# A change to a kernel

A Trainium2 kernel in raw Bass. Each change is traced through the code before it is run; then its result is given, and at the end why.

## The kernel

This version passes the check below. Parts that the changes do not touch are left out, as marked.

~~~python
import concourse.bass as bass
from concourse import mybir
from contextlib import ExitStack, contextmanager
F32 = mybir.dt.float32
F32R = mybir.dt.float32r
U8 = mybir.dt.uint8
ALU = mybir.AluOpType
ACT = mybir.ActivationFunctionType
AX = mybir.AxisListType
class Chain:
    def __init__(self, eng, sem):
        self.eng, self.sem, self.base, self.n = eng, sem, 1, 0
    def link(self, ins):
        self.n += 1
        ins.then_inc(self.sem, 1)
        self.eng.wait_ge(self.sem, self.base + self.n)
# ... lines 17 to 24 left out
def perceiver_attention(nc, ctx_rows, x_in, keep_mask, ln_x_g, ln_x_b, ln_l_g, ln_l_b, wq, wkv, wout,
                        ln_o_g, ln_o_b, gate, x_out):
    B, M, D = x_in.shape
    N = ctx_rows.shape[1]
    P = 128
    HD = 64
# ... lines 31 to 33 left out
    KD = D // P
# ... lines 35 to 39 left out
    KT = (KEYS + P - 1) // P
# ... lines 41 to 44 left out
    HB = B // 2
# ... lines 46 to 49 left out
    QP = PAIRS // 2
    HM = HB * M
    with ExitStack() as ctx:
        def sb(name, shape, dt=F32, where=ctx):
            return where.enter_context(nc.sbuf_tensor("a_" + name, shape, dt))
        def ps(name, shape):
            return ctx.enter_context(nc.psum_tensor("a_" + name, shape, F32))
        def sem(name):
            return nc.alloc_semaphore("a_" + name)
# ... lines 59 to 95 left out
        tanh_g = sb("tanh_g", [P, 1])
# ... lines 97 to 120 left out
        w_loaded = [sem(f"w_loaded{n}") for n in range(2 * KD)]
        w_hi_done = sem("w_hi_done")
        w_lo_done = sem("w_lo_done")
        wq_loaded = sem("wq_loaded")
# ... lines 125 to 129 left out
        const_done = sem("const_done")
        zero_v = sem("zero_v")
        tanh_done = sem("tanh_done")
# ... lines 133 to 176 left out
        NEXT = [0, 0, 0, 0, 0, 0, 2, 2]
        PREP = [0, 0, 0, 2, 2, 2, 0, 0]
        P_FROM = [sum(PREP[:hp]) for hp in range(PAIRS)]
        def extras(i, hp):
            own = OWN if i else FIRST_OWN
            first = 2 * KT - sum(own[hp:])
            vs = [("v", i, v) for v in range(first, first + own[hp])]
            if i + 1 < B:
                first = sum(NEXT[:hp])
# ... lines 186 to 232 left out
        def _(sp):
# ... lines 234 to 245 left out
            def load_weights(n):
                k, half = n % KD, n // KD
# ... lines 248 to 307 left out
        def _(pool):
# ... lines 309 to 332 left out
        def _(act):
# ... lines 334 to 353 left out
            def values(i, v):
                half, t = divmod(v, KT)
# ... lines 356 to 374 left out
            def exponent(n, x):
                act.wait_ge(max_done, 2 * n + x + 1)
                nc.scalar.activation(probs[0:M, x, 0:KEYS], probs[0:M, x, 0:KEYS], ACT.Exp, scale=-1.0,
                                     bias=neg_max[0:M, x:x + 1], accum_out=row_sum[0:M, x:x + 1]).then_inc(exp_done, 1)
# ... lines 379 to 392 left out
            for u in range(2 * KD):
                h, k = divmod(u, KD)
                act.wait_ge(l_tr_done, u + 1)
                nc.scalar.activation(lat_t[:, k, HM * h:HM * h + HM], l_bank(u)[:, 0:HM], ACT.Identity, scale=gain_l[:, k:k + 1],
                                     bias=bias_l[:, k:k + 1]).then_inc(lat_t_done, 1)
# ... lines 398 to 437 left out
        def _(pe):
            def three(out, hi_l, lo_l, hi_r, lo_r, first, last):
                nc.tensor.matmul(out, hi_l, hi_r, start=first, stop=False)
                nc.tensor.matmul(out, hi_l, lo_r, start=False, stop=False)
                return nc.tensor.matmul(out, lo_l, hi_r, start=False, stop=last)
# ... lines 443 to 463 left out
            def values(i, v):
                half, t = divmod(v, KT)
# ... lines 466 to 517 left out
            def attend(n):
                i, hp = divmod(n, PAIRS)
                half = hp // QP
# ... lines 521 to 610 left out
        def _(dve):
# ... lines 612 to 630 left out
            def normalise(tiles):
                for t in tiles:
                    n = CROWS[t]
                    nc.vector.tensor_scalar(rows[0:n, t, :], rows[0:n, t, :], mean_var[0:n, t, 0:1], rstd[0:n, t:t + 1],
                                            ALU.subtract, ALU.mult).then_inc(norm_done, 1)
# ... lines 636 to 645 left out
            def queries(u):
# ... lines 647 to 649 left out
                nc.vector.scalar_tensor_tensor(qs_lo[:, :, m, :], src, SCALE, qs_hi[:, :, m, :].bitcast(F32), ALU.mult, ALU.subtract).then_inc(q_lo_done, 1)
            def keys(n, part):
                c, w = PART[part]
                dve.wait_ge(k_hi_done, 2 * n + part + 1)
                nc.vector.tensor_tensor(k_lo[:, c:c + w], kv_bank("k", n, part)[:, 0:w], k_hi[:, c:c + w].bitcast(F32),
                                        ALU.subtract).then_inc(kv_sem("k", n, part), 1)
# ... lines 656 to 689 left out
            def finish(i):
# ... lines 691 to 695 left out
                nc.vector.scalar_tensor_tensor(tail[0:M, :], tail[0:M, :], tanh_g[0:M, 0:1], res[0:M, :], ALU.mult, ALU.add).then_inc(x_done, 1)
            def weights(n):
                dve.wait_ge(w_hi_done, n + 1)
                hi, lo = ((wk_hi, wk_lo), (wv_hi, wv_lo))[n // KD]
                nc.vector.tensor_tensor(lo[:, n % KD, :], stage[n % KD], hi[:, n % KD, :].bitcast(F32), ALU.subtract).then_inc(w_lo_done, 1)
            def low_latents(h):
                for k in range(KD):
                    dve.wait_ge(lt_hi_done, KD * h + k + 1)
                    at = (slice(0, P), slice(HB * h, HB * h + HB), k)
                    nc.vector.tensor_tensor(lt_lo[at], lat_t[:, k, HM * h:HM * h + HM].rearrange("p (b q) -> p b q", q=M), lt_hi[at].bitcast(F32),
                                            ALU.subtract).then_inc(lt_lo_done, 1)
# ... lines 707 to 720 left out
            for b in range(B):
                nc.vector.tensor_scalar(lat[0:M, b, :], lat[0:M, b, :], l_mean_var[0:M, b, 0:1], l_rstd[0:M, b:b + 1],
                                        ALU.subtract, ALU.mult).then_inc(l_norm_done, 1)
            dve.wait_ge(const_done, 2)
# ... lines 725 to 744 left out
            dve.wait_ge(tanh_done, 1)
            dve.wait_ge(o_gain_loaded, 48)
            dve.wait_ge(const_done, 5)
# ... lines 748 to 792 left out
def three(nc, out, left_hi, left_lo, right_hi, right_lo, start, stop):
    nc.tensor.matmul(out, left_hi, right_hi, start=start, stop=False)
    nc.tensor.matmul(out, left_hi, right_lo, start=False, stop=False)
    return nc.tensor.matmul(out, left_lo, right_hi, start=False, stop=stop)
TOP = 2
# ... lines 798 to 801 left out
class ExpertTensors:
    def __init__(self, nc, name, ctx, B, D, E, core, last):
        P = 128
        KD, FG = D // P, HIDDEN // E
        def sb(n, shape, dt=F32, where=ctx):
            return where.enter_context(nc.sbuf_tensor(f"{name}_{n}", shape, dt))
# ... lines 808 to 812 left out
        self.y_got = self.x_res = None
        if last:
            with ExitStack() as back:
                self.y_got = sb("y_got", [P, B, TOP, D], where=back)
# ... lines 817 to 819 left out
def gated_experts(nc, name, x_in, router_t, router_bias, pieces, gate, gates, y_pairs, x_out, core, tensors=None, ahead=None):
    B, M, D = x_in.shape
    P = 128
    T = B * M
    HB = B // 2
    KD = D // P
# ... lines 826 to 834 left out
    RING = 4
# ... lines 836 to 840 left out
    with ExitStack() as ctx:
        def sb(n, shape, dt=F32, where=ctx):
            return where.enter_context(nc.sbuf_tensor(f"{name}_{n}", shape, dt))
        def sem(n):
            return nc.alloc_semaphore(f"{name}_{n}")
# ... lines 846 to 848 left out
        x_tok, y_got, x_res = tensors.x_tok, tensors.y_got, tensors.x_res
# ... lines 850 to 857 left out
        tanh_g = sb("tanh_g", [P, 1])
# ... lines 859 to 881 left out
        before, starts_of = (cut(E, E) for _ in range(2))
# ... lines 883 to 905 left out
        x_loaded = [sem(f"x_loaded{n}") for n in range(B // 2)]
        c_loaded = sem("c_loaded")
# ... lines 908 to 910 left out
        y_loaded = [sem(f"y_loaded{b}") for b in range(B)]
        x_again = sem("x_again")
        x_stored = sem("x_stored")
        const_done = sem("const_done")
        tanh_done = sem("tanh_done")
# ... lines 916 to 932 left out
        def both(n):
            return [sem(f"{n}_{q}") for q in range(2)]
# ... lines 935 to 941 left out
        SIZE = (CORE, TAIL)
# ... lines 943 to 953 left out
        def wait_low(eng, q, g, c):
            eng.wait_ge((wlo_pool, wlo_dve)[by_dve(g, c)][q], LOW0 + low_count[g, c])
# ... lines 956 to 967 left out
        def _(sp):
            for n in range(B // 2):
                sp.dma_start(x_tok[0:M, 2 * n:2 * n + 2, :], x_in[2 * n:2 * n + 2].rearrange("b p d -> p b d")).then_inc(x_loaded[n], 16)
            def load(q, n):
                g, c = divmod(n, PIECES)
                if n >= RING:
                    wait_low(sp, q, *divmod(n - RING, PIECES))
                elif q:
                    wait_low(sp, 0, G - 1, PIECES - RING + n)
                sp.dma_start(raw[:, n % RING, :], pieces[g, c, :, :]).then_inc(raw_loaded[n % RING][q], 16)
            sp.dma_start(r_t, router_t.rearrange("(k p) e -> p k e", p=P), allow_slow_non_contiguous=True).then_inc(c_loaded, 16)
            sp.dma_start(tanh_g[:, :], gate.to_broadcast([P, 1])).then_inc(c_loaded, 16)
            if router_bias is not None:
                sp.dma_start(r_bias[0:M, :], router_bias.rearrange("(a e) -> a e", a=1).to_broadcast([M, E])).then_inc(c_loaded, 16)
            def load_again():
                if x_out is not None:
                    sp.dma_start(x_res[0:M, :, :], x_in.rearrange("b p d -> p b d")).then_inc(x_again, 16)
# ... lines 985 to 1000 left out
            for b in range(B):
                first = 1 + TOP * M * b
                sp.dma_start(y_got[0:M, b, :, :], y_pairs[first:first + TOP * M, :].rearrange("(m k) d -> m k d", k=TOP)).then_inc(y_loaded[b], 16)
# ... lines 1004 to 1008 left out
        def _(pool):
            for q in range(2):
                pool.sem_inc(wlo_pool[q], LOW0)
            nc.gpsimd.memset(ident[:, :], 0.0).then_inc(const_done, 1)
            nc.gpsimd.memset(earlier, 1.0).then_inc(const_done, 1)
            nc.gpsimd.memset(ones, 1.0).then_inc(const_done, 1)
            nc.gpsimd.memset(eps, EPS).then_inc(const_done, 1)
            nc.gpsimd.memset(table[:, :], 0.0).then_inc(const_done, 1)
            nc.gpsimd.memset(before, 1.0).then_inc(const_done, 1)
            for n in range(4):
                nc.gpsimd.memset(sums[n][:, 0:HB, :], 0.0).then_inc(const_done, 1)
            pool.wait_ge(const_done, 10)
            nc.gpsimd.affine_select(out=ident[:, :], in_=ident[:, :], compare_op=ALU.not_equal, fill=1.0, base=0,
                                    pattern=[[-1, P]], channel_multiplier=1).then_inc(const_done, 1)
            nc.gpsimd.affine_select(out=earlier, in_=earlier, compare_op=ALU.is_gt, fill=0.0, base=0,
                                    pattern=[[1, P]], channel_multiplier=-1).then_inc(const_done, 1)
            nc.gpsimd.affine_select(out=before, in_=before, compare_op=ALU.is_gt, fill=0.0, base=0,
                                    pattern=[[1, E], [-1, E]], channel_multiplier=0).then_inc(const_done, 1)
            def low_weights(q, first, end):
                for n in range(first, end):
                    g, c = divmod(n, PIECES)
                    if not by_dve(g, c):
                        pool.wait_ge(whi_done[q], n + 1)
                        nc.gpsimd.tensor_tensor(split_dst(wab_lo, wy_lo, c), raw[:, n % RING, :],
                                                split_dst(wab_hi, wy_hi, c).bitcast(F32), ALU.subtract).then_inc(wlo_pool[q], 1)
# ... lines 1034 to 1058 left out
        def _(act):
            act.wait_ge(c_loaded, 16 * (2 if router_bias is None else 3))
            nc.scalar.activation(tanh_g[:, :], tanh_g[:, :], ACT.Tanh).then_inc(tanh_done, 1)
            act.wait_ge(const_done, 10)
            def split(q, g, c):
                n = PIECES * g + c
                act.wait_ge(raw_loaded[n % RING][q], 16 * (n // RING + 1))
                nc.scalar.activation(split_dst(wab_hi, wy_hi, c), raw[:, n % RING, :], ACT.Copy).then_inc(whi_done[q], 1)
            def deviations(h):
                b = slice(HB * h, HB * h + HB)
                act.wait_ge(var_done, h + 1)
                nc.scalar.activation(std[0:M, b], mean_var[0:M, b, 1], ACT.Sqrt, bias=eps[0:M, :]).then_inc(std_done, 1)
            def move_batch(b):
                act.wait_ge(tr_done, b + 1)
                nc.scalar.activation(xn_t[:, :, M * b:M * b + M], banks[:, TURN + b % 4, :].rearrange("p (k q) -> p k q", q=P)[:, :, 0:M],
                                     ACT.Copy).then_inc(xn_done, 1)
# ... lines 1075 to 1082 left out
            def move_tokens(q, s):
                act.wait_ge(st_ready[q], s + 1)
                nc.scalar.activation(x_hi[:, s, :, :], token_bank(s).rearrange("p (k q) -> p k q", q=P), ACT.Copy).then_inc(xhi_done[q], 1)
            def high_hidden(q, g, s):
                act.wait_ge(t_ready[q], SIZE[q] * g + s + 1)
                nc.scalar.activation(ht_hi[:, s, :, :], banks[:, HT_T + s % 2, 0:FG].rearrange("p (f t) -> p f t", t=P),
                                     ACT.Copy).then_inc(hi_done[q], 1)
# ... lines 1090 to 1145 left out
        def _(pe):
            pe.wait_ge(const_done, 13)
# ... lines 1148 to 1164 left out
            pe.wait_ge(c_loaded, 16 * (2 if router_bias is None else 3))
# ... lines 1166 to 1175 left out
            flat = "p b e -> p (b e)"
            nc.tensor.matmul(banks[:, POS, B * E:2 * B * E], ones[0:M, :], chosen[0:M, :, :].rearrange(flat), start=True, stop=True).then_inc(count_ready, 1)
            nc.tensor.matmul(banks[0:M, POS, 0:B * E], earlier[0:M, 0:M], chosen[0:M, :, :].rearrange(flat), start=True, stop=True).then_inc(count_ready, 1)
# ... lines 1179 to 1218 left out
            def first_group(q, turning, experts):
                size = SIZE[q]
# ... lines 1221 to 1237 left out
            def other_groups(q):
                size = SIZE[q]
# ... lines 1240 to 1265 left out
        def _(dve):
# ... lines 1267 to 1283 left out
            def statistics(pair):
                dve.wait_ge(x_loaded[pair], 16)
# ... lines 1286 to 1288 left out
            def variances(h):
                for b in range(HB * h, HB * h + HB):
                    ins = nc.vector.bn_aggr(mean_var[0:M, b, :], stats[0:M, b, :])
                ins.then_inc(var_done, 1)
            def normalise(h):
                dve.wait_ge(std_done, h + 1)
                own.link(nc.vector.reciprocal(rstd[0:M, HB * h:HB * h + HB], std[0:M, HB * h:HB * h + HB]))
                for b in range(HB * h, HB * h + HB):
                    nc.vector.tensor_scalar(x_tok[0:M, b, :], x_tok[0:M, b, :], mean_var[0:M, b, 0:1], rstd[0:M, b:b + 1],
                                            ALU.subtract, ALU.mult).then_inc(norm_done, 1)
# ... lines 1299 to 1307 left out
            dve.wait_ge(const_done, 13)
# ... lines 1309 to 1311 left out
            else:
                dve.wait_ge(c_loaded, 48)
# ... lines 1314 to 1322 left out
            nc.vector.tensor_scalar(picked, rank[0:M, :, :], TOP - 0.5, None, ALU.is_lt).then_inc(chosen_done, 1)
            own.link(nc.vector.tensor_reduce(l_max[0:M, :], logits[0:M, :, :], axis=AX.X, op=ALU.max))
            nc.vector.tensor_tensor(p_exp[0:M, :, :], logits[0:M, :, :], l_max[0:M, :].unsqueeze(2).to_broadcast([M, B, E]), ALU.subtract).then_inc(shift_done, 1)
# ... lines 1326 to 1375 left out
            dve.wait_ge(tanh_done, 1)
            own.link(nc.vector.tensor_scalar(p_sum[0:M, :], p_sum[0:M, :], tanh_g[0:M, 0:1], None, ALU.mult))
            own.link(nc.vector.tensor_tensor(gates[0:M, :, :], gates[0:M, :, :], p_sum[0:M, :].unsqueeze(2).to_broadcast([M, B, TOP]), ALU.mult))
            def split(q, g, c):
                n = PIECES * g + c
                dve.wait_ge(whi_done[q], n + 1)
                nc.vector.tensor_tensor(split_dst(wab_lo, wy_lo, c), raw[:, n % RING, :], split_dst(wab_hi, wy_hi, c).bitcast(F32),
                                        ALU.subtract).then_inc(wlo_dve[q], 1)
            def low_tokens(q, s):
                dve.wait_ge(xhi_done[q], s + 1)
                nc.vector.tensor_tensor(x_lo[:, s, :, :], token_bank(s).rearrange("p (k q) -> p k q", q=P),
                                        x_hi[:, s, :, :].bitcast(F32), ALU.subtract).then_inc(xlo_done[q], 1)
            def low_hidden(q, g, s):
                dve.wait_ge(hi_done[q], SIZE[q] * g + s + 1)
                nc.vector.tensor_tensor(ht_lo[:, s, :, :], banks[:, HT_T + s % 2, 0:FG].rearrange("p (f t) -> p f t", t=P),
                                        ht_hi[:, s, :, :].bitcast(F32), ALU.subtract).then_inc(lo_done[q], 1)
# ... lines 1392 to 1399 left out
            def group(q, g, turning):
                size = SIZE[q]
# ... lines 1402 to 1412 left out
                low_hidden(q, g, size - 1)
                given = 0
                for s in range(size):
                    add(q, g, s)
                    if g + 1 < G:
                        due = len(SHARED) * (s + 1) // size
# ... lines 1419 to 1421 left out
            low_tokens(0, 0)
            low_tokens(0, 1)
# ... lines 1424 to 1427 left out
            with dve.If(used > CORE):
                dve.wait_ge(add_done[0], ADD0 + CORE * G)
                for s in range(TAIL):
                    low_tokens(1, s)
# ... lines 1432 to 1436 left out
            for b in range(B):
                dve.wait_ge(y_loaded[b], 16)
                for k in range(TOP):
                    ins = nc.vector.scalar_tensor_tensor(x_res[0:M, b, :], y_got[0:M, b, k, :], gates[0:M, b, k:k + 1], x_res[0:M, b, :],
                                                         ALU.mult, ALU.add)
                    if k == 0:
                        own.link(ins)
                ins.then_inc(x_done, 1)
class ContextAhead:
# ... lines 1446 to 1455 stand in the diff
            for d in tensor.shape[1:]:
                size *= d
            if c < 2:
                w.append(sb(("wk", "wv")[c], [P, KD, W]))
# ... lines 1460 to 1476 stand in the diff
    B, M, D = x_in.shape
    P = 128
    H = 16
    HD = D // H
    KD = D // P
    QH = P // HD
    HH = H // 2
    T = B * M
    HT = T // 2
    HB = B // 2
    BJ = ahead.width // QH
    J = BJ // B
    BANK = 512
    RING = 4
    EPS = 1e-5
    SCALE = HD ** -0.5
    with ExitStack() as ctx:
        def sb(n, shape, dt=F32, where=ctx):
# ... lines 1495 to 1504 stand in the diff
        bo_b = sb("bo_b", [P, D])
        bias = sb("b_qkv", [P, 3, KD])
        q_bias = sb("q_bias", [P, KD])
        s_max = sb("s_max", [P, 2, 2, HH])
        s_sum = sb("s_sum", [P, 2, 2, HH])
        tanh_g = sb("tanh_g", [P, 1])
        eps = sb("eps", [P, 1])
        ident = sb("ident", [P, P])
        stats = sb("stats", [P, B, 6])
        mean_var = sb("mean_var", [P, B, 2])
# ... lines 1515 to 1528 stand in the diff
        y_loaded = [sem(f"y_loaded{b}") for b in range(B)]
        const_done = sem("const_done")
        zero_k = sem("zero_k")
        tanh_done = sem("tanh_done")
        bo_done = sem("bo_done")
        q_bias_done = sem("q_bias_done")
        mid_done = sem("mid_done")
# ... lines 1536 to 1539 left out
        wq_hi_done = sem("wq_hi_done")
        wq_lo_done = sem("wq_lo_done")
        wo_hi_done = sem("wo_hi_done")
        wo_lo_done = sem("wo_lo_done")
        kv_ready = sem("kv_ready")
# ... lines 1545 to 1557 left out
        t_done = sem("t_done")
        o_ready = sem("o_ready")
        ohi_done = sem("ohi_done")
        olo_done = sem("olo_done")
        out_ready = sem("out_ready")
        x_done = sem("x_done")
# ... lines 1564 to 1571 stand in the diff
        assert len(bank_use) % 4 == 0
        def fill_bank(*key):
# ... lines 1574 to 1600 stand in the diff
            sp.wait_ge(x_stored, 16 * B)
        @block.gpsimd
        def _(pool):
            nc.gpsimd.memset(ident[:, :], 0.0).then_inc(const_done, 1)
            nc.gpsimd.memset(eps[:, :], EPS).then_inc(const_done, 1)
# ... lines 1606 to 1620 stand in the diff
                for r in range(QH):
                    p = slice(HD * r, HD * r + HD)
                    ins = nc.scalar.activation(k_bd[p, c, :, J * r:J * r + J], fill_bank("k", c)[p, 0:BJ].rearrange("p (b j) -> p b j", j=J),
                                               ACT.Identity, bias=bias[p, 1, c:c + 1])
                ins.then_inc(fill_free("k", c), 1)
            def move_values(c):
                act.wait_ge(kv_ready, 2 * c + 2)
                nc.scalar.activation(v_t[:, c, :], fill_bank("v", c)[:, 0:BJ], ACT.Identity, bias=bias[:, 2, c:c + 1]).then_inc(fill_free("v", c), 1)
            def deviations(h):
                act.wait_ge(var_done, h + 1)
                b = slice(HB * h, HB * h + HB)
                nc.scalar.activation(std[0:M, b], mean_var[0:M, b, 1], ACT.Sqrt, bias=eps[0:M, :]).then_inc(std_done, 1)
            def move_tokens(b):
                act.wait_ge(xt_ready, b + 1)
                nc.scalar.activation(xn_hi[:, :, M * b:M * b + M], fill_bank("x", b).rearrange("p (k q) -> p k q", q=P)[:, :, 0:M],
                                     ACT.Copy).then_inc(xhi_done, 1)
# ... lines 1637 to 1649 stand in the diff
            act.wait_ge(const_done, 2)
# ... lines 1651 to 1669 stand in the diff
                act.wait_ge(vn_ready, b + 1)
                if b == 0:
                    act.wait_ge(mid_done, B)
                nc.scalar.activation(v_nat[0:J, b, :], banks[0:J, VN + b % 4, :], ACT.Copy).then_inc(vn_done, 1)
            def exponent(n):
                act.wait_ge(sub_done, n + 1)
                nc.scalar.activation(probs[0:M, n % 2, :], probs[0:M, n % 2, :], ACT.Exp).then_inc(exp_done, 1)
            def move_t(n, r):
# ... lines 1678 to 1680 left out
                nc.scalar.activation(probs_t[0:J, n % 2, 4 * M * r:4 * M * r + 4 * M], banks[0:J, TP + r % 2, 0:4 * M], ACT.Copy).then_inc(t_done, 1)
# ... lines 1682 to 1685 left out
            for n in range(B):
# ... lines 1687 to 1691 left out
                nc.scalar.activation(xn_hi[:, :, M * n:M * n + M], banks[:, O, 0:KD * M].rearrange("p (k q) -> p k q", q=M),
                                     ACT.Copy).then_inc(ohi_done, 1)
        @block.tensor
        def _(pe):
            pe.wait_ge(ahead.w_loaded, 32)
# ... lines 1697 to 1699 left out
            def context(c):
                pe.wait_ge(ahead.piece_loaded[c], 16)
                for kind, w in (("k", ahead.wk), ("v", ahead.wv)):
                    wait_bank(kind, c)
                    for k in range(KD):
                        for r in range(QH):
                            h = QH * c + r
                            ins = nc.tensor.matmul(fill_bank(kind, c)[HD * r:HD * r + HD, 0:BJ], w[:, k, HD * h:HD * h + HD],
                                                   ahead.pieces[c][:, k, BJ * r:BJ * r + BJ], start=(k == 0), stop=(k == KD - 1))
                    ins.then_inc(kv_ready, 1)
            def tokens(b):
                pe.wait_ge(norm_done, b + 1)
                wait_bank("x", b)
                for k in range(KD):
                    ins = nc.tensor.transpose(fill_bank("x", b)[:, P * k:P * k + M], x_norm[b // HB][0:M, b % HB, P * k:P * k + P], ident[0:M, 0:M])
                ins.then_inc(xt_ready, 1)
            def queries(n):
                h, m = divmod(n, KD)
                wait_bank("q", n)
# ... lines 1719 to 1741 stand in the diff
                    pe.wait_ge(vn_done, b - 3)
                for c in range(KD):
                    ins = nc.tensor.transpose(banks[0:J, VN + b % 4, P * c:P * c + P], v_t[:, c, J * b:J * b + J], ident[:, :])
                ins.then_inc(vn_ready, 1)
            def scores(n):
                if n >= 2:
# ... lines 1748 to 1754 stand in the diff
                    pe.wait_ge(t_done, 4 * n + r - 1)
                for x in range(4):
                    h = 4 * r + x
                    ins = nc.tensor.transpose(banks[0:J, TP + r % 2, M * x:M * x + M], probs[0:M, n % 2, J * h:J * h + J], ident[0:M, 0:M])
                ins.then_inc(t_ready, 1)
            def attend(n):
# ... lines 1761 to 1763 left out
                for h in range(H):
                    p, c = HD * (h % QH), M * (h // QH)
                    ins = nc.tensor.matmul(banks[p:p + HD, O, c:c + M], v_nat[0:J, n, HD * h:HD * h + HD], probs_t[0:J, n % 2, M * h:M * h + M],
                                           start=True, stop=True)
                ins.then_inc(o_ready, 1)
            def project(n):
# ... lines 1770 to 1773 left out
                for k in range(KD):
                    ins = three(nc, banks[0:M, Y, :], xn_hi[:, k, t], xn_lo[:, k, t], wo_hi[:, k, :], wo_lo[:, k, :], k == 0, k == KD - 1)
# ... lines 1776 to 1793 left out
                transposes(n, 3)
                if n:
                    project(n - 1)
                attend(n)
            project(B - 1)
        @block.vector
# ... lines 1800 to 1812 stand in the diff
            def variances(h):
                for b in range(HB * h, HB * h + HB):
                    ins = nc.vector.bn_aggr(mean_var[0:M, b, :], stats[0:M, b, :])
                ins.then_inc(var_done, 1)
            def normalise(h):
                b0 = HB * h
                dve.wait_ge(std_done, h + 1)
                own.link(nc.vector.reciprocal(rstd[0:M, b0:b0 + HB], std[0:M, b0:b0 + HB]))
                for b in range(b0, b0 + HB):
                    nc.vector.tensor_scalar(x_norm[h][0:M, b - b0, :], x_mid[0:M, b, :], mean_var[0:M, b, 0:1], rstd[0:M, b:b + 1],
                                            ALU.subtract, ALU.mult).then_inc(norm_done, 1)
# ... lines 1824 to 1855 stand in the diff
                s = s_banks(n)[:, :, 0:HH * J].rearrange("p r (h j) -> p r h j", j=J)
                dve.wait_ge(s_ready, n + 1)
                own.link(nc.vector.tensor_reduce(s_max[0:M, n % 2, :, :], s, axis=AX.X, op=ALU.max))
                if n >= 2:
                    dve.wait_ge(t_ready, 4 * (n - 2) + 4)
                nc.vector.tensor_tensor(probs[0:M, n % 2, :].rearrange("p (r h j) -> p r h j", h=HH, j=J), s, rows(s_max, n), ALU.subtract).then_inc(sub_done, 1)
            def divide(n):
                p = probs[0:M, n % 2, :].rearrange("p (r h j) -> p r h j", h=HH, j=J)
# ... lines 1864 to 1868 left out
            def finish(n):
                dve.wait_ge(out_ready, n + 1)
                dve.wait_ge(base_done, n + 1)
                nc.vector.scalar_tensor_tensor(x_mid[0:M, n, :], banks[0:M, Y, :], tanh_g[0:M, 0:1], x_mid[0:M, n, :],
                                               ALU.mult, ALU.add).then_inc(x_done, 1)
            def low_output(n):
                dve.wait_ge(ohi_done, n + 1)
                t = slice(M * n, M * n + M)
                nc.vector.tensor_tensor(xn_lo[:, :, t], banks[:, O, 0:KD * M].rearrange("p (k q) -> p k q", q=M), xn_hi[:, :, t].bitcast(F32),
                                        ALU.subtract).then_inc(olo_done, 1)
# ... lines 1879 to 1890 left out
def flamingo_layers(nc, x, ctx_1024, mask_BxS2_bk0, g_xattn, g_ffn,
# ... lines 1892 to 1895 left out
    B, M, D = x.shape
    P = 128
# ... lines 1898 to 1903 left out
    with ExitStack() as ctx:
        gates = ctx.enter_context(nc.sbuf_tensor("gates", [P, B, TOP], F32))
        least = -(-B * M * TOP // P)
        even = m_wg_t.shape[1] * -(-B * M * TOP // m_wg_t.shape[1] // P)
        with nc.cleanup_on_exit(), ExitStack() as held:
            with ExitStack() as early:
                tensors = ExpertTensors(nc, "f", early, B, D, f_router_b.shape[0], least + least % 2, False)
            ahead = ContextAhead(nc, held, (tensors.wab_hi, tensors.wab_lo, tensors.x_hi, tensors.x_lo), B * M, g_ctx, g_wk_t, g_wv_t)
            with nc.cleanup_on_exit():
                gated_experts(nc, "f", x1, f_router_w, f_router_b, f_pieces, g_ffn[0:1], gates, y1, None, least + least % 2, tensors, ahead)
            strided_attention(nc, x1, y1, gates, ahead, g_wq_t, g_bias, g_wo_t, g_bo, g_xattn[1:2], x3)
        with nc.cleanup_on_exit():
            gated_experts(nc, "m", x3, m_wg_t, None, m_pieces, g_ffn[1:2], gates, y2, out, even)
# ... lines 1917 to 1922 left out
def weight_pieces(np, w_a, w_b, w_y):
    E, D, F = w_a.shape
    P = 128
    KD, FG = D // P, HIDDEN // E
    G, FC = F // FG, FG // P
    ab = np.stack([np.asarray(w).reshape(E, KD, P, G, FG) for w in (w_a, w_b)], axis=4)
    ab = ab.transpose(3, 2, 0, 1, 4, 5).reshape(G, P, -1, D).transpose(0, 2, 1, 3)
    y = np.asarray(w_y).reshape(E, G, FC, P, D).transpose(1, 0, 2, 3, 4).reshape(G, E * FC, P, D)
    return np.ascontiguousarray(np.concatenate([ab, y], axis=1))
def context_pieces(np, rows, heads, together):
    B, N, D = rows.shape
    P = 128
    J, C = N // heads, heads // together
    a = rows[:, 0:J * heads, :].reshape(B, J, C, together, D // P, P)
    return np.ascontiguousarray(a.transpose(2, 4, 5, 3, 0, 1).reshape(C, D // P, P, together * B * J))
def kernel(**inputs):
    import numpy as _np
    import concourse.bacc as _bacc
    from concourse import mybir as _mybir
    from concourse.bass_utils import run_bass_kernel_spmd as _run
    nc = _bacc.Bacc("TRN2", target_bir_lowering=False, num_devices=1, dynamic_dma_scratch_size=4096)
    arrays, args = {}, []
# ... lines 1945 to 1951 stand in the diff
    for name in _INS:
        a = _np.ascontiguousarray(inputs[name])
        arrays[name] = a
        args.append(nc.dram_tensor(name, a.shape, _mybir.dt.from_np(a.dtype), kind="ExternalInput").ap())
    args.append(nc.dram_tensor("out", inputs["x"].shape, F32, kind="ExternalOutput").ap())
# ... lines 1957 to 1959 left out
~~~

## The check

Each version is built for the chip and then run in the instruction-level simulator with its race detector on. The run must end, and the outputs must be finite and agree with the reference within bounds. A version can fail by a data race, a semaphore race, a deadlock, NaN or inf, wrong values, a read of memory that it has not written, or a refusal by the build. The simulator fills memory that was never written with NaN and refuses most reads of bytes that still belong to an earlier tile.

## Change 1, to the kernel above

~~~diff
--- before.py
+++ after.py
@@ -1446,10 +1446,10 @@
     def __init__(self, nc, ctx, over, tokens, ctx_pieces, wk_t, wv_t):
         self.ctx_pieces, self.wk_t, self.wv_t = ctx_pieces, wk_t, wv_t
         KD, P, self.width = ctx_pieces.shape[1:]
-        W = wk_t.shape[1]
+        W = wk_t.shape[2]
         def sb(n, shape, dt=F32, where=ctx):
             return where.enter_context(nc.sbuf_tensor("ahead_" + n, shape, dt))
-        w, self.pieces, xn = [], [], []
+        w, self.pieces, self.rest, xn = [], [], [], []
         for c, tensor in enumerate(over):
             room = KD * self.width + (KD * W if c < 2 else 0)
             size = 1
@@ -1460,17 +1460,16 @@
                 with ExitStack() as early:
                     xn.append(sb(("xn_hi", "xn_lo")[c], [P, KD, tokens], F32R, where=early))
             self.pieces.append(sb(f"piece{c}", [P, KD, self.width]))
-            sb(f"rest{c}", [P, size - room])
+            self.rest.append(sb(f"rest{c}", [P, size - room]))
         self.wk, self.wv = w
         self.xn_hi, self.xn_lo = xn
         self.flat = [t[:, :, :].rearrange("p k n -> p (k n)") for t in self.pieces]
         self.w_loaded = nc.alloc_semaphore("ahead_w_loaded")
         self.piece_loaded = [nc.alloc_semaphore(f"ahead_piece_loaded{c}") for c in range(4)]
     def start(self, eng):
-        eng.dma_start(self.wk[:, :, :], self.wk_t.rearrange("(k p) n -> p k n", p=128)).then_inc(self.w_loaded, 16)
-        eng.dma_start(self.wv[:, :, :], self.wv_t.rearrange("(k p) n -> p k n", p=128)).then_inc(self.w_loaded, 16)
+        eng.dma_start(self.wk[:, :, :], self.wk_t).then_inc(self.w_loaded, 16)
+        eng.dma_start(self.wv[:, :, :], self.wv_t).then_inc(self.w_loaded, 16)
         self.load_piece(eng, 0)
-        self.load_piece(eng, 1)
     def load_piece(self, eng, c):
         eng.dma_start(self.pieces[c][:, :, :], self.ctx_pieces[c].rearrange("k p n -> p k n")).then_inc(self.piece_loaded[c], 16)
 def strided_attention(nc, x_in, y_pairs, gates, ahead, wq_t, bias_qkv, wo_t, bo, gate, x_out):
@@ -1495,10 +1494,15 @@
             return where.enter_context(nc.sbuf_tensor("g_" + n, shape, dt))
         def sem(n):
             return nc.alloc_semaphore("g_" + n)
+        with ExitStack() as early:
+            first_lo = sb("first_lo", [P, RING, TOP, D], F32R, where=early)
         y_got = sb("y_got", [P, RING, TOP, D])
         with ExitStack() as early:
-            wq_raw, wo_raw = (sb(n, [P, KD, D], where=early) for n in ("wq_raw", "wo_raw"))
-        wq_lo, wo_lo, wq_hi, wo_hi = (sb(n, [P, KD, D], F32R) for n in ("wq_lo", "wo_lo", "wq_hi", "wo_hi"))
+            wq_raw, _, wo_raw = (sb(n, [P, KD, D], where=early) for n in ("wq_raw", "between", "wo_raw"))
+        wq_lo, wq_hi = (sb(n, [P, KD, D], F32R) for n in ("wq_lo", "wq_hi"))
+        with ExitStack() as early:
+            y_more = sb("y_more", [P, B - RING, TOP, D], where=early)
+        wo_lo, wo_hi = (sb(n, [P, KD, D], F32R) for n in ("wo_lo", "wo_hi"))
         k_bd = sb("k_bd", [P, KD, B, QH * J])
         v_t = sb("v_t", [P, KD, BJ])
         x_mid = sb("x_mid", [P, B, D])
@@ -1515,14 +1519,17 @@
         std = sb("std", [P, B])
         rstd = sb("rstd", [P, B])
         xn_hi, xn_lo = ahead.xn_hi, ahead.xn_lo
-        x_norm = [t[:, KD * T:KD * T + HB * D].rearrange("p (b d) -> p b d", d=D) for t in ahead.flat[0:2]]
-        q_t = ahead.flat[2][:, 0:KD * T].rearrange("p (k t) -> p k t", t=T)
+        x_norm = [y_got[:, :, 0, :], ahead.flat[0][:, KD * T:KD * T + HB * D].rearrange("p (b d) -> p b d", d=D)]
+        first_lo = first_lo[:, :, 1, 0:HT]
+        q_late = ahead.flat[2][:, 0:KD * HT].rearrange("p (k t) -> p k t", t=HT)
+        q_t = [[*(ahead.rest[2][:, HT * k:HT * k + HT] for k in range(KD - 1)), ahead.rest[3][:, 0:HT]], [q_late[:, k, :] for k in range(KD)]]
         probs = ahead.flat[2][:, KD * T:KD * T + 2 * H * J].rearrange("p (u n) -> p u n", u=2)
         probs_t = ahead.flat[3][:, 0:2 * H * M].rearrange("p (u n) -> p u n", u=2)
         v_nat = y_got[:, :, :, :].rearrange("p u k d -> p (u k) d")
         banks = ctx.enter_context(nc.psum_tensor("g_banks", [P, 8, BANK], F32))
         S, VN, TP, O, Y = 0, 4, 4, 6, 7
         c_loaded = sem("c_loaded")
+        bias_loaded = sem("bias_loaded")
         wq_loaded = sem("wq_loaded")
         wo_loaded = sem("wo_loaded")
         x_loaded = [sem(f"x_loaded{n}") for n in range(B // 2)]
@@ -1564,8 +1571,8 @@
         x_stored = sem("x_stored")
         chain = sem("chain")
         bank_use = {}
-        for kind, n in (("k", 0), ("v", 0), ("k", 1), ("v", 1), *(("x", b) for b in range(HB)), ("k", 2), ("v", 2),
-                        *(("q", m) for m in range(KD)), *(("x", b) for b in range(HB, B)), *(("q", m) for m in range(KD, 2 * KD)),
+        for kind, n in (("k", 0), ("v", 0), *(("x", b) for b in range(HB)), ("k", 1), ("v", 1), *(("q", m) for m in range(KD)),
+                        ("k", 2), ("v", 2), *(("x", b) for b in range(HB, B)), *(("q", m) for m in range(KD, 2 * KD)),
                         ("k", 3), ("v", 3)):
             bank_use[kind, n] = len(bank_use)
         BANK_USES = len(bank_use) // 4
@@ -1574,27 +1581,31 @@
             return banks[:, bank_use[key] % 4, :]
         def fill_free(*key):
             return bank_free[bank_use[key] % 4]
+        def sums_of(b):
+            return y_got[0:M, b, :, :] if b < RING else y_more[0:M, b - RING, :, :]
         def s_banks(n):
             return banks[0:M, S + 2 * (n % 2):S + 2 * (n % 2) + 2, :]
         block = ctx.enter_context(nc.Block())
         @block.sync
         def _(sp):
-            sp.dma_start(bias[:, :, :], bias_qkv).then_inc(c_loaded, 16)
+            def load_pair(n):
+                sp.dma_start(x_mid[0:M, 2 * n:2 * n + 2, :], x_in[2 * n:2 * n + 2].rearrange("b p d -> p b d")).then_inc(x_loaded[n], 16)
+                for b in (2 * n, 2 * n + 1):
+                    first = 1 + TOP * M * b
+                    sp.dma_start(sums_of(b), y_pairs[first:first + TOP * M, :].rearrange("(m k) d -> m k d", k=TOP)).then_inc(y_loaded[b], 16)
+            load_pair(0)
+            sp.dma_start(bias[:, :, :], bias_qkv).then_inc(bias_loaded, 16)
+            load_pair(1)
+            sp.dma_start(wq_raw[:, :, :], wq_t).then_inc(wq_loaded, 16)
+            ahead.load_piece(sp, 1)
+            load_pair(2)
+            load_pair(3)
+            ahead.load_piece(sp, 2)
             sp.dma_start(tanh_g[:, :], gate.to_broadcast([P, 1])).then_inc(c_loaded, 16)
             sp.dma_start(bo_b[0:M, :], bo.rearrange("(a n) -> a n", a=1).to_broadcast([M, D])).then_inc(c_loaded, 16)
-            def load_sums(b):
-                first = 1 + TOP * M * b
-                sp.dma_start(y_got[0:M, b % RING, :, :], y_pairs[first:first + TOP * M, :].rearrange("(m k) d -> m k d", k=TOP)).then_inc(y_loaded[b], 16)
-            for n in range(B // 2):
-                sp.dma_start(x_mid[0:M, 2 * n:2 * n + 2, :], x_in[2 * n:2 * n + 2].rearrange("b p d -> p b d")).then_inc(x_loaded[n], 16)
-                if 2 * n < RING:
-                    load_sums(2 * n)
-                    load_sums(2 * n + 1)
-            sp.dma_start(wq_raw[:, :, :], wq_t.rearrange("(k p) n -> p k n", p=P)).then_inc(wq_loaded, 16)
-            for b in range(RING, B):
-                sp.wait_ge(mid_done, b - RING + 1)
-                load_sums(b)
-            sp.dma_start(wo_raw[:, :, :], wo_t.rearrange("(k p) n -> p k n", p=P)).then_inc(wo_loaded, 16)
+            ahead.load_piece(sp, 3)
+            sp.wait_ge(mid_done, B)
+            sp.dma_start(wo_raw[:, :, :], wo_t).then_inc(wo_loaded, 16)
             for b in range(B):
                 sp.wait_ge(x_done, b + 1)
                 sp.dma_start(x_out[b, :, :], x_mid[0:M, b, :]).then_inc(x_stored, 16)
@@ -1606,15 +1617,14 @@
             pool.wait_ge(const_done, 2)
             nc.gpsimd.affine_select(out=ident[:, :], in_=ident[:, :], compare_op=ALU.not_equal, fill=1.0, base=0,
                                     pattern=[[-1, P]], channel_multiplier=1).then_inc(const_done, 1)
+            nc.gpsimd.memset(k_bd[:, :, :, :], 0.0).then_inc(zero_k, 1)
             pool.wait_ge(bo_done, 1)
             for b in range(B):
                 pool.wait_ge(norm_done, b + 1)
                 nc.gpsimd.tensor_tensor(x_mid[0:M, b, :], x_mid[0:M, b, :], bo_b[0:M, :], ALU.add).then_inc(base_done, 1)
         @block.scalar
         def _(act):
-            ahead.load_piece(act, 2)
-            act.wait_ge(c_loaded, 48)
-            nc.scalar.activation(tanh_g[:, :], tanh_g[:, :], ACT.Tanh).then_inc(tanh_done, 1)
+            act.wait_ge(bias_loaded, 16)
             nc.scalar.activation(q_bias[:, :], bias[:, 0, :], ACT.Copy, scale=SCALE).then_inc(q_bias_done, 1)
             def move_keys(c):
                 act.wait_ge(kv_ready, 2 * c + 1)
@@ -1637,13 +1647,11 @@
             def move_queries(n):
                 h, m = divmod(n, KD)
                 act.wait_ge(q_ready, n + 1)
-                nc.scalar.activation(q_t[:, m, HT * h:HT * h + HT], fill_bank("q", n)[:, 0:HT], ACT.Identity, bias=q_bias[:, m:m + 1],
+                nc.scalar.activation(q_t[h][m], fill_bank("q", n)[:, 0:HT], ACT.Identity, bias=q_bias[:, m:m + 1],
                                      scale=SCALE).then_inc(fill_free("q", n), 1)
             act.wait_ge(zero_k, 1)
-            for c in range(2):
-                move_keys(c)
-                move_values(c)
-            ahead.load_piece(act, 3)
+            move_keys(0)
+            move_values(0)
             act.wait_ge(wq_loaded, 16)
             for k in range(KD):
                 nc.scalar.activation(wq_hi[:, k, :], wq_raw[:, k, :], ACT.Copy).then_inc(wq_hi_done, 1)
@@ -1651,19 +1659,23 @@
             deviations(0)
             for b in range(HB):
                 move_tokens(b)
-            move_keys(2)
-            move_values(2)
+            move_keys(1)
+            move_values(1)
             act.wait_ge(q_bias_done, 1)
             for n in range(KD):
                 move_queries(n)
             deviations(1)
-            act.wait_ge(wo_loaded, 16)
-            for k in range(KD):
-                nc.scalar.activation(wo_hi[:, k, :], wo_raw[:, k, :], ACT.Copy).then_inc(wo_hi_done, 1)
+            move_keys(2)
+            move_values(2)
             for b in range(HB, B):
                 move_tokens(b)
             for n in range(KD, 2 * KD):
                 move_queries(n)
+            act.wait_ge(c_loaded, 32)
+            nc.scalar.activation(tanh_g[:, :], tanh_g[:, :], ACT.Tanh).then_inc(tanh_done, 1)
+            act.wait_ge(wo_loaded, 16)
+            for k in range(KD):
+                nc.scalar.activation(wo_hi[:, k, :], wo_raw[:, k, :], ACT.Copy).then_inc(wo_hi_done, 1)
             move_keys(3)
             move_values(3)
             def element(b):
@@ -1719,23 +1731,25 @@
                 t = slice(HT * h, HT * h + HT)
                 c = slice(P * m, P * m + P)
                 for k in range(KD):
-                    ins = three(nc, fill_bank("q", n)[:, 0:HT], wq_hi[:, k, c], wq_lo[:, k, c], xn_hi[:, k, t], xn_lo[:, k, t], k == 0, k == KD - 1)
+                    ins = three(nc, fill_bank("q", n)[:, 0:HT], wq_hi[:, k, c], wq_lo[:, k, c], xn_hi[:, k, t], xn_lo[:, k, t] if h else first_lo[:, k, :],
+                                k == 0, k == KD - 1)
                 ins.then_inc(q_ready, 1)
-            context(0)
-            context(1)
-            pe.wait_ge(const_done, 3)
-            for b in range(HB):
-                tokens(b)
-            context(2)
-            pe.wait_ge(wq_lo_done, KD)
-            for h in range(2):
-                if h:
-                    for b in range(HB, B):
-                        tokens(b)
+            def half(h):
                 for b in range(HB * h, HB * h + HB):
                     pe.wait_ge(fill_free("x", b), bank_use["x", b] // 4 + 1)
                 for n in range(KD * h, KD * h + KD):
                     queries(n)
+            context(0)
+            pe.wait_ge(const_done, 3)
+            for b in range(HB):
+                tokens(b)
+            context(1)
+            pe.wait_ge(wq_lo_done, KD)
+            half(0)
+            context(2)
+            for b in range(HB, B):
+                tokens(b)
+            half(1)
             context(3)
             def element(b):
                 if b >= 4:
@@ -1748,7 +1762,7 @@
                     pe.wait_ge(sub_done, n - 1)
                 for c in range(KD):
                     at = QH * J * (c % 2)
-                    ins = nc.tensor.matmul(s_banks(n)[:, c // 2, at:at + QH * J], q_t[:, c, M * n:M * n + M], k_bd[:, c, n, :], start=True, stop=True)
+                    ins = nc.tensor.matmul(s_banks(n)[:, c // 2, at:at + QH * J], q_t[n // HB][c][:, M * (n % HB):M * (n % HB) + M], k_bd[:, c, n, :], start=True, stop=True)
                 ins.then_inc(s_ready, 1)
             def transposes(n, r):
                 if 4 * n + r >= 2:
@@ -1800,13 +1814,12 @@
         def _(dve):
             dve.sem_inc(chain, 1)
             own = Chain(dve, chain)
-            nc.vector.memset(k_bd[:, :, :, :], 0.0).then_inc(zero_k, 1)
             def combine(b):
                 if b % 2 == 0:
                     dve.wait_ge(x_loaded[b // 2], 16)
                 dve.wait_ge(y_loaded[b], 16)
                 for k in range(TOP):
-                    own.link(nc.vector.scalar_tensor_tensor(x_mid[0:M, b, :], y_got[0:M, b % RING, k, :], gates[0:M, b, k:k + 1], x_mid[0:M, b, :],
+                    own.link(nc.vector.scalar_tensor_tensor(x_mid[0:M, b, :], sums_of(b)[:, k, :], gates[0:M, b, k:k + 1], x_mid[0:M, b, :],
                                                             ALU.mult, ALU.add))
                 dve.sem_inc(mid_done, 1)
                 return nc.vector.bn_stats(stats[0:M, b, :], x_mid[0:M, b, :])
@@ -1824,32 +1837,32 @@
             def low_tokens(b):
                 dve.wait_ge(xhi_done, b + 1)
                 t = slice(M * b, M * b + M)
-                nc.vector.tensor_tensor(xn_lo[:, :, t], fill_bank("x", b).rearrange("p (k q) -> p k q", q=P)[:, :, 0:M],
+                nc.vector.tensor_tensor(xn_lo[:, :, t] if b >= HB else first_lo[:, :, t], fill_bank("x", b).rearrange("p (k q) -> p k q", q=P)[:, :, 0:M],
                                         xn_hi[:, :, t].bitcast(F32), ALU.subtract).then_inc(fill_free("x", b), 1)
+            def low_query_weights(k):
+                dve.wait_ge(wq_hi_done, k + 1)
+                nc.vector.tensor_tensor(wq_lo[:, k, :], wq_raw[:, k, :], wq_hi[:, k, :].bitcast(F32), ALU.subtract).then_inc(wq_lo_done, 1)
             for b in range(HB):
                 ins = combine(b)
             own.link(ins)
             variances(0)
-            for k in range(KD):
-                dve.wait_ge(wq_hi_done, k + 1)
-                nc.vector.tensor_tensor(wq_lo[:, k, :], wq_raw[:, k, :], wq_hi[:, k, :].bitcast(F32), ALU.subtract).then_inc(wq_lo_done, 1)
+            normalise(0)
+            for b in range(HB):
+                low_query_weights(b)
+                low_tokens(b)
+            for b in range(HB, B):
+                ins = combine(b)
+            own.link(ins)
+            variances(1)
+            dve.wait_ge(kv_ready, 2)
+            normalise(1)
+            for b in range(HB, B):
+                low_tokens(b)
             dve.wait_ge(tanh_done, 1)
             nc.vector.tensor_scalar(bo_b[0:M, :], bo_b[0:M, :], tanh_g[0:M, 0:1], None, ALU.mult).then_inc(bo_done, 1)
-            dve.wait_ge(kv_ready, 4)
-            normalise(0)
-            combine(HB)
-            combine(HB + 1)
-            for b in range(HB):
-                low_tokens(b)
-            combine(HB + 2)
-            own.link(combine(HB + 3))
-            variances(1)
             for k in range(KD):
                 dve.wait_ge(wo_hi_done, k + 1)
                 nc.vector.tensor_tensor(wo_lo[:, k, :], wo_raw[:, k, :], wo_hi[:, k, :].bitcast(F32), ALU.subtract).then_inc(wo_lo_done, 1)
-            normalise(1)
-            for b in range(HB, B):
-                low_tokens(b)
             def rows(t, n):
                 return t[0:M, n % 2, :, :].unsqueeze(3).to_broadcast([M, 2, HH, J])
             def lower(n):
@@ -1945,7 +1958,7 @@
     inputs["f_pieces"] = weight_pieces(_np, inputs["L0_ffn_w1"], inputs["L0_ffn_w3"], inputs["L0_ffn_w2"])
     inputs["m_pieces"] = weight_pieces(_np, *(_np.swapaxes(_np.asarray(inputs["L1_ffn_" + w]), 1, 2) for w in ("W1", "W2", "W3")))
     for n in "qkvo":
-        inputs[f"g_w{n}_t"] = _np.asarray(inputs["L1_xattn_W" + n]).T
+        inputs[f"g_w{n}_t"] = _np.asarray(inputs["L1_xattn_W" + n]).T.reshape(4, 128, 512).transpose(1, 0, 2)
     inputs["g_bias_qkv"] = _np.stack([_np.asarray(inputs["L1_xattn_b" + n]).reshape(-1, 128).T for n in "qkv"], axis=1)
     inputs["m_wg_t"] = _np.asarray(inputs["L1_ffn_Wg"]).T
     inputs["g_ctx"] = context_pieces(_np, _np.asarray(inputs["ctx_1024"]), 16, 4)
~~~

### Trace

1. The hunks in order.
 - `ContextAhead`: `W` from `shape[2]`, the `rest` tensors kept, weight DMAs unrearranged, `load_piece(eng, 1)` gone from `start`.
 - Buffers: `first_lo` under `y_got`, spacer `between`, `y_more` under `wo_lo`/`wo_hi`.
 - Views: `x_norm[0]` in `y_got`, `q_t` split over `rest[2]`, `rest[3]` and `flat[2]`; new semaphore `bias_loaded`.
 - `bank_use` order; `sums_of`; SP load order; the `k_bd` memset moved to Pool; ACT order; PE order; `scores` index; DVE order; host reshape of the four weights.

2. Host layout. `.T.reshape(4, 128, 512).transpose(1, 0, 2)` puts row 128k+p at `[p, k, :]`, exactly what `"(k p) n -> p k n"` gave. The shape is [128, 4, 512], so `shape[2]` is 512, the old W. `wk`, `wv`, `wq_raw` and `wo_raw` are [128, 4, 512], and all four DMAs take the new form. Element counts and dtypes match.

3. Addresses of the weight group, in units of KD*D = 2048 fp32 (8 KiB). The early group is `wq_raw` at 0, `between` at 1, `wo_raw` at 2. After its release `wq_lo` takes 0 and `wq_hi` takes 1. `y_more` is [P, 4, 2, 512] = 4096 elements, units 2 and 3. After its release `wo_lo` takes 2 and `wo_hi` 3. So each low part lies exactly over its raw, element for element, and the total stays four units: no growth.

4. Can `wo_raw` land on unread `y_more`? SP has `sp.wait_ge(mid_done, B)` before that DMA. `dve.sem_inc(mid_done, 1)` follows both `own.link` calls of each combine, and each link waits for completion. At 8, every `y_more` read is complete. ACT's `wo_hi` write into unit 3 sits behind `wo_loaded`, which follows the same wait. The y DMAs themselves were waited through `y_loaded[b]`. Ordered.

5. `y_got` reuse. `first_lo` and `y_got` have the same size and start. `x_norm[0]` is `y_got[:, :, 0, :]`, and the low parts use `[:, :, 1, 0:HT]`: disjoint columns. RING, HB and KD are all 4 (`load_pair(3)` fixes B at 8), and HT must fit a bank's 512 columns, so 0:HT fits D. DVE runs combine 0..3 with all reads linked before `normalise(0)` writes `y_got[b, 0]`. `low_tokens(0)` to `low_tokens(3)` come later still. Nothing reloads `y_got`, since `sums_of(4..7)` goes to `y_more`.

6. Who later overwrites `y_got`? `v_nat` does, from ACT. ACT reaches it only after `move_queries(7)`, which waits `q_ready` 8. PE completes matmuls in program order, so the transposes of `x_norm[0]` and the reads of `first_lo` in `half(0)` are finished by then. DVE's `first_lo` writes reached PE through `fill_free("x", b)`. The new tenants are gone before `v_nat` arrives.

7. Banks by hand. Uses are k0 0, v0 1, x0..x3 2..5, k1 6, v1 7, q0..q3 8..11, k2 12, v2 13, x4..x7 14..17, q4..q7 18..21, k3 22, v3 23: 24 in all, `BANK_USES` 6 as before. PE issues context(0), tokens 0..3, context(1), queries 0..3, context(2), tokens 4..7, queries 4..7, context(3): the same order. Bank 0 serves k0, x2, q0, k2, x6, q6. The x2 wait in `half(0)` is 4//4+1 = 2, met by k0's free and then x2's; x6 needs 5, the fifth free there. x0 sits on bank 2 and needs 1, with k1 making it 2 only later. The body of `wait_bank` is left out; its call sites are unchanged.

8. Does the order close a cycle?
 - DVE `normalise(0)` needs `std_done` 1; ACT gives it after `zero_k`, `move_keys(0)`, `move_values(0)`, the `wq_hi` pieces and `var_done` 1. Pool writes zero before its `bo_done` wait, and context(0) needs only DMAs.
 - DVE interleaves `low_query_weights(b)` with `low_tokens(b)`. ACT has posted four `wq_hi_done`, and tokens(b) needs `norm_done` b+1, already queued. x2 needs k0 moved, which ACT did earlier.
 - context(1) needs bank 2 from `low_tokens(0)` and bank 3 from `low_tokens(1)`, which do not wait for context(1).
 - `half(0)` needs `wq_lo_done` 4: met. ACT moves k1, v1, q0..q3, then waits `var_done` 2. DVE combine 4..7 and `variances(1)` need only DMAs.
 - tokens(4) needs `norm_done` 5 after `std_done` 2; x6 needs k2 moved, which ACT does before `move_tokens(4)`.
 - ACT tanh waits `c_loaded` 32; the two DMAs are issued before SP's `mid_done` wait. DVE waits `tanh_done` only after `low_tokens(7)`, so `move_queries` is not blocked. k3 on bank 2 waits for q4's free. No cycle appears.

9. The context pieces. `xn_hi` covers the start of piece 0: ACT writes it after `xt_ready` 1, behind context(0) on PE. `x_norm[1]` starts KD*T into piece 0 and is guarded by `dve.wait_ge(kv_ready, 2)`, k0 and v0 both done. `xn_lo` covers piece 1, which context(1) now reads late. Does a low write come early? For b < HB the target is `first_lo`; for b = 4, `xhi_done` 5 stands behind `xt_ready` 5, behind context(1) and context(2). `low_output` is later still. Closed.

10. Queries. `q_late` is in piece 2, written after `q_ready` 5, which follows context(2). `q_t[0]` lies in `rest[2]` and `rest[3]`, separate from pieces, so `probs` and `probs_t` do not touch it. Batch n reads `q_t[n // HB][c]` at `M * (n % HB)`: n=0 gives half 0 column 0, n=3 gives 3M, n=7 gives half 1 column 3M. Whether `rest[2]` holds 3*HT columns depends on dimensions and tensor shapes left out. These bytes are written by ACT before the last bank frees; the wait before `scores` lies in omitted lines.

11. Loads and moved waits. Each `piece_loaded[c]` gets one DMA: 0 in `start`, 1 to 3 from SP; PE waits 16 on each. `bias_loaded` 16 precedes the first bias use on ACT. `c_loaded` now totals 32, matching its visible wait, and `bo_b` reaches DVE through `tanh_done`. Pool memset of `k_bd` in SBUF is legal, and `zero_k` orders ACT's writes. Pool's bias addition to `x_mid[b]` waits `norm_done` b+1, after normalise read it.

12. DVE statistics: the last `bn_stats` of each half is linked before `variances(h)`, and `normalise(h)` waits on `std_done`, which comes after `var_done`. ACT's reads of the first half's `mean_var` and DVE's writes of the second half use different bytes.

13. Weighing: no order, value or count fault is found. The riskiest new access is `first_lo` and `x_norm[0]` living in `y_got`; it is closed by the linked combines before `normalise(0)` and by ACT's `q_ready` waits before `v_nat`. The residual doubt is the capacity of `rest[2]`. The forecast is a pass.

Verdict before the run: it passes the check (chance of passing: 86 in 100).

### Result

The version passed the check. It also gave the right result on a Trainium2 chip.

## Why change 1 passed

A near version failed with a data race:

~~~text
RaceCondition: Single-core race (core 0)
WRITE(ahead_piece2) without proper synchronization with prior op WRITE(ahead_piece2) that updates ahead_piece_loaded2 to 16, but this WRITE only waited on ahead_piece_loaded2 >= 0 since its last clear or decrement (16 increments before that are not counted). The prior op is SDMA packets on HWDGE queue of SP (qSPDynamicHW) engines 0,1,2,3,4,5,6,7,8,9,10,11,12,13,14,15 (#311 on engine 0).
[cut]
~~~

From that version to this one:

~~~diff
--- before.py
+++ after.py
@@ -1450,5 +1450,5 @@
         def sb(n, shape, dt=F32, where=ctx):
             return where.enter_context(nc.sbuf_tensor("ahead_" + n, shape, dt))
-        w, self.pieces, xn = [], [], []
+        w, self.pieces, self.rest, xn = [], [], [], []
         for c, tensor in enumerate(over):
             room = KD * self.width + (KD * W if c < 2 else 0)
@@ -1461,5 +1461,5 @@
                     xn.append(sb(("xn_hi", "xn_lo")[c], [P, KD, tokens], F32R, where=early))
             self.pieces.append(sb(f"piece{c}", [P, KD, self.width]))
-            sb(f"rest{c}", [P, size - room])
+            self.rest.append(sb(f"rest{c}", [P, size - room]))
         self.wk, self.wv = w
         self.xn_hi, self.xn_lo = xn
@@ -1522,5 +1522,6 @@
         x_norm = [y_got[:, :, 0, :], ahead.flat[0][:, KD * T:KD * T + HB * D].rearrange("p (b d) -> p b d", d=D)]
         first_lo = first_lo[:, :, 1, 0:HT]
-        q_t = ahead.flat[2][:, 0:KD * T].rearrange("p (k t) -> p k t", t=T)
+        q_late = ahead.flat[2][:, 0:KD * HT].rearrange("p (k t) -> p k t", t=HT)
+        q_t = [[*(ahead.rest[2][:, HT * k:HT * k + HT] for k in range(KD - 1)), ahead.rest[3][:, 0:HT]], [q_late[:, k, :] for k in range(KD)]]
         probs = ahead.flat[2][:, KD * T:KD * T + 2 * H * J].rearrange("p (u n) -> p u n", u=2)
         probs_t = ahead.flat[3][:, 0:2 * H * M].rearrange("p (u n) -> p u n", u=2)
@@ -1647,5 +1648,5 @@
                 h, m = divmod(n, KD)
                 act.wait_ge(q_ready, n + 1)
-                nc.scalar.activation(q_t[:, m, HT * h:HT * h + HT], fill_bank("q", n)[:, 0:HT], ACT.Identity, bias=q_bias[:, m:m + 1],
+                nc.scalar.activation(q_t[h][m], fill_bank("q", n)[:, 0:HT], ACT.Identity, bias=q_bias[:, m:m + 1],
                                      scale=SCALE).then_inc(fill_free("q", n), 1)
             act.wait_ge(zero_k, 1)
@@ -1762,5 +1763,5 @@
                 for c in range(KD):
                     at = QH * J * (c % 2)
-                    ins = nc.tensor.matmul(s_banks(n)[:, c // 2, at:at + QH * J], q_t[:, c, M * n:M * n + M], k_bd[:, c, n, :], start=True, stop=True)
+                    ins = nc.tensor.matmul(s_banks(n)[:, c // 2, at:at + QH * J], q_t[n // HB][c][:, M * (n % HB):M * (n % HB) + M], k_bd[:, c, n, :], start=True, stop=True)
                 ins.then_inc(s_ready, 1)
             def transposes(n, r):
~~~

The place most easily broken is where the first half's queries live. Queries 0 to 3 are now computed in `half(0)`, which PE issues before `context(2)`, and SP loads piece 2 with no wait in front of `ahead.load_piece(sp, 2)`. In the near version `q_t = ahead.flat[2][:, 0:KD * T]` made `move_queries(0)` write into piece 2, while ACT had met nothing that waits on `ahead_piece_loaded2`: its `q_ready` wait covers matmuls issued before PE's `pe.wait_ge(ahead.piece_loaded[c], 16)` for c = 2. The message says this: a WRITE of `ahead_piece2` that waited only for `ahead_piece_loaded2 >= 0`, against the SP queue's DMA write. It does not name the second instruction; the two versions differ only in where `q_t` lies, so it is the ACT write in `move_queries`.

The passing version sends half 0 to `ahead.rest[2]` and `ahead.rest[3]`, tensors outside every piece. Only half 1 goes to `q_late` in piece 2. Its `act.wait_ge(q_ready, n + 1)` needs `q_ready` 5, and PE reaches that query after `context(2)`, hence after waiting for the piece and reading it. The PSUM page of the Trainium skill states that matmuls start and complete in program order, so those reads are finished. The rule that decides, that a write over a DMA's destination must wait for its completion, is the message's.

The trace in hindsight. The forecast was right. Step 10 decided it: half 0 in `rest[2]` and `rest[3]` is "separate from pieces", and half 1 is written after `q_ready` 5, behind `context(2)`. It did not spell out that the half 0 writes precede any wait on piece 2, and step 13 named `first_lo` and `x_norm[0]` in `y_got` as the riskiest access instead.

Step 9's "`low_output` is later still" holds although its callers are left out: it waits for `ohi_done`, which ACT posts only after `move_values(3)`. Step 7 rested on the omitted body of `wait_bank`, and step 10 on omitted sizes and an omitted wait before `scores`. The pass settles the capacity of `rest[2]` for 3*HT columns, and the chip gave the right result.

To carry over. When a computation is moved ahead of the step that waits for a DMA-loaded buffer, check whether its results are stored in that buffer, and that the storing engine's waits imply the load has landed and its readers are done.
